# Vision-transformer layer: patch embedding, linear attention, top-two mixture of experts

A Trainium2 kernel in raw Bass, and a series of changes to it. Each change is traced through the code, then its result is given.

The kernel handles 16 images as 8 pairs, each pair in 64 slots: four chunks of 512 tokens times 16 experts. `for_slots` interleaves the experts of pair `m` with the embedding, normalisation and attention of pair `m + 1`, with the middle pairs inside a `Fori` loop. The tensor engine writes eight PSUM banks, Scalar, Vector and Pool split the elementwise work, and SP moves data between HBM and SBUF. Expert products use weights and activations split into a high and a low part, and the two gate shares come from the tanh of half the logit margin. Every buffer is allocated explicitly, and semaphores with running counts order each reader after its writer and each reuse after its last reader.

## The inputs

The reference program's inputs, by name, type and shape:

~~~text
x: float32 [16, 1, 128, 512]
L0_tok_W: float32 [64, 64]
L0_tok_b: float32 [64]
L0_tok_pos_embed: float32 [1, 1024, 64]
L0_attn_Wk: float32 [64, 64]
L0_attn_bk: float32 [64]
L0_attn_Wq: float32 [64, 64]
L0_attn_bq: float32 [64]
L0_attn_Wv: float32 [64, 64]
L0_attn_bv: float32 [64]
L0_attn_Wr: float32 [64, 64]
L0_attn_br: float32 [64]
L0_ffn_gate_w: float32 [64, 16]
L0_ffn_gate_b: float32 [16]
L0_ffn_w1: float32 [16, 64, 128]
L0_ffn_w2: float32 [16, 64, 128]
L0_ffn_w3: float32 [16, 128, 64]
~~~

## The kernel

This version passes the check below. Parts that the changes do not touch are left out, as marked.

~~~python
from contextlib import ExitStack
import concourse.bass as bass
from concourse import mybir
F32 = mybir.dt.float32
F32R = mybir.dt.float32r
U32 = mybir.dt.uint32
ACT = mybir.ActivationFunctionType
ALU = mybir.AluOpType
AX_X = mybir.AxisListType.X
P = 128
IMAGES, MELS, FRAMES = 16, 128, 512
PATCH = 8
E = 64
MP, FP = MELS // PATCH, FRAMES // PATCH
TOKENS = MP * FP
ROWS = TOKENS // E
HEAD = 8
EXPERTS, HIDDEN = 16, 128
EPS = 1e-5
PAIRS = IMAGES // 2
BLOCKS = TOKENS // P
CHUNK = 512
TILES = CHUNK // P
CHUNKS = 2 * TOKENS // CHUNK
SLOTS = CHUNKS * EXPERTS
EPAIRS = EXPERTS // 2
SHIFTED = FRAMES - PATCH + 1
SILUS, HIDS, GATED = 4, 4, 4
EARLY = 2
EMBED, ADD1, ADD_BIAS = 0, (0, 1), (26, 27)
MEAN1, CENTER1, SQUARE1, VAR1, SCALE1 = (7, 9), (8, 9), (9, 11), (10, 12), (10, 11)
QKV = tuple(range(14, 22))
QKV_OUT = QKV
KPART, KTURN, KMAX, KSPREAD, KSUB = (19, 23), 26, 25, 27, (28, 29)
QMAX, QCENTER = (20, 25), (23, 24)
EXPS, KSUM, CONTEXT, CMASK, MIX, MSCALE = 31, 32, 33, 33, 35, 36
QSUM, QSCALE, QTURN = (33, 34), (33, 35), (38, 39)
ATTENDED, ADD2 = (40, 42), (40, 42)
MEAN2, CENTER2, SQUARE2, VAR2, SCALE2 = (41, 42), (41, 44), (42, 47), (45, 47), (46, 49)
ROUTE = {1: 0, 2: 16, 3: 33, 0: 51}
Z_TURN, Z_HI, Z_LO, LOGITS, LOGITS_OUT = 0, 0, 0, 3, 3
TOP, SHARES, GATES, GATES_TURN, GATES_OUT = 4, 5, 6, 8, 8
FOLD = {0: 5, 1: 5, 2: 7, 3: 12}
FINISH = {0: 5, 1: 5, 2: 7, 3: 11}
def vit_kernel(nc, x, tok_w, tok_b, pos, wk, bk, wq, bq, wv, bv, wr, br, gate_w, gate_b, w1, w2, w3, out):
    embed_dram = nc.dram_tensor("embed_scratch", (2, TOKENS, E), F32, kind="Internal").ap()
    gates_dram = nc.dram_tensor("gates_scratch", (2, EXPERTS, CHUNK), F32, kind="Internal").ap()
    with ExitStack() as ctx:
        def sb(name, shape, dt=F32):
            return ctx.enter_context(nc.sbuf_tensor(name, shape, dt))
        def bank(name):
            return ctx.enter_context(nc.psum_tensor(name, [P, 512], F32))
        def sem(name):
            return ctx.enter_context(nc.semaphore(name))
# ... lines 55 to 102 left out
        margin = sb("margin", [P, TILES])
        half_tanh = sb("half_tanh", [P, TILES])
        share = [sb(f"share{n}", [P, TILES]) for n in range(2)]
        hot = [sb(f"hot{n}", [P, TILES, EXPERTS]) for n in range(2)]
        weighted = [sb(f"weighted{n}", [P, TILES, EXPERTS]) for n in range(2)]
        gates = sb("gates", [P, TILES, EXPERTS])
        gatesT = sb("gatesT", [TILES * EXPERTS, P])
        gate_rows = [sb(f"gate_rows{n}", [P, EPAIRS, CHUNK]) for n in range(2)]
        silu = [sb(f"silu{n}", [P, CHUNK]) for n in range(SILUS)]
        hid = [sb(f"hid{n}", [P, CHUNK]) for n in range(HIDS)]
        gated = [sb(f"gated{n}", [P, CHUNK]) for n in range(GATED)]
        acc = [sb(f"acc{n}", [P, CHUNK]) for n in range(2)]
        result = [sb(f"result{n}", [P, TILES, E]) for n in range(2)]
        h1_ps = [bank(f"h1_ps{n}") for n in range(2)]
        h2_ps = [bank(f"h2_ps{n}") for n in range(2)]
        y_ps = bank("y_ps")
        tail_ps = bank("tail_ps")
        att_ps = [bank(f"att_ps{n}") for n in range(2)]
        passed = sem("passed")
        tok_w_loaded = sem("tok_w_loaded")
        embed_in = sem("embed_in")
        small_in = sem("small_in")
        experts_in = sem("experts_in")
        pool_const = sem("pool_const")
        setup_perm = sem("setup_perm")
# ... lines 128 to 192 left out
        gates_stored = sem("gates_stored")
        early_rows_in = [sem(f"early_rows_in{n}") for n in range(2)]
        gate_rows_in = [sem(f"gate_rows_in{n}") for n in range(2)]
        h1_done = sem("h1_done")
        h2_done = sem("h2_done")
        silu_done = sem("silu_done")
        hid_done = sem("hid_done")
        y_done = sem("y_done")
        gated_done = sem("gated_done")
        acc_done = sem("acc_done")
        folded = sem("folded")
        result_ready = sem("result_ready")
        result_out = [sem(f"result_out{n}") for n in range(2)]
        EMBED_DMAS = 1 + 1
        SMALL_DMAS = 8 + 1 + 6 + 2 + 1
        block = ctx.enter_context(nc.Block())
        def reuse(eng, last_use, count):
            if not isinstance(count, int) or count > 0:
                eng.wait_ge(last_use, count)
        def lone_wait(eng, signal, count):
            eng.wait_ge(signal, count)
            eng.sem_inc(passed, 1)
        def before(m, c):
            return (m, c - 1) if c else (m - 1, CHUNKS - 1)
        def projected(m, k):
            c, e = divmod(k, EXPERTS)
            if e % 2 == 0:
                return None
            if e >= 3:
                return m, c, (e - 3) // 2
            started = c > 0 or not isinstance(m, int) or m > 0
            return (*before(m, c), EPAIRS - 1) if started else None
        def place(c):
            t0 = c % (CHUNKS // 2) * TILES
            return c // (CHUNKS // 2), slice(t0, t0 + TILES)
        def split(m, c):
            return CHUNKS * m + (1, 3, 2, 4)[c]
        def uses(m, c):
            return CHUNKS // 2 * m + c // 2 + 1
        def for_slots(eng, attend, experts):
            for k in range(SLOTS):
                attend(0, k)
            for k in range(SLOTS):
                experts(0, k)
                attend(1, k)
            with eng.Fori(1, PAIRS - 1) as m:
                for k in range(SLOTS):
                    experts(m, k)
                    attend(m + 1, k)
            for k in range(SLOTS):
                experts(PAIRS - 1, k)
        def for_routes(m, k, route):
            for c in range(1, CHUNKS):
                if ROUTE[c] <= k < ROUTE[c] + EXPERTS:
                    route(m, c, k - ROUTE[c])
        @block.sync
        def _(sp):
            def load_rows(m):
                for b in range(2):
                    for i in range(PATCH):
                        row = x[2 * m + b, 0, i, :]
                        src = bass.AP(tensor=row.tensor, offset=row.offset,
                                      ap=[[1, PATCH], [PATCH * FRAMES, MP], [1, SHIFTED]])
                        p0 = b * E + i * PATCH
                        sp.dma_start(rows[p0:p0 + PATCH, :, 0:SHIFTED], src).then_inc(rows_in, 16)
            def spread_gates(m, c):
                n, ring = CHUNKS * m + c, c % 2
                lone_wait(sp, gatesT_ready, n + 1)
                sp.dma_start(gates_dram[ring].rearrange("e (t s) -> t e s", s=P),
                             gatesT[:, :]).then_inc(gates_stored, 16)
                lone_wait(sp, gates_stored, 16 * (n + 1))
                if not isinstance(n, int) or n > 1:
                    lone_wait(sp, gated_done, EPAIRS * (n - 1))
                for qs, rows_loaded in ((slice(0, EARLY), early_rows_in), (slice(EARLY, EPAIRS), gate_rows_in)):
                    for half in range(2):
                        src = gates_dram[ring].rearrange("(q a) t -> a q t", a=2)[half, qs]
                        sp.dma_start(gate_rows[ring][half * E:(half + 1) * E, qs, :],
                                     src.partition_broadcast(E)).then_inc(rows_loaded[ring], 16)
            def store(m, c):
                b, blocks = place(c)
                lone_wait(sp, result_ready, CHUNKS * m + c + 1)
                dst = out[2 * m + b, blocks.start * P:blocks.stop * P, :].rearrange("(t s) e -> s t e", s=P)
                sp.dma_start(dst, result[c % 2][:, :, :]).then_inc(result_out[c % 2], 16)
            def store_embedding(m):
                if not isinstance(m, int) or m > 0:
                    lone_wait(sp, attended, 2 * m)
                for u in range(2):
                    lone_wait(sp, emb_ready, 4 * m + 2 * u + 2)
                    for b in range(2):
                        dst = embed_dram[b, u * CHUNK:(u + 1) * CHUNK, :].rearrange("(t s) e -> s t e", s=P)
                        sp.dma_start(dst, emb[:, u * TILES:(u + 1) * TILES, b, :]).then_inc(emb_stored, 16)
            def load_channels(m):
                lone_wait(sp, emb_stored, 64 * (m + 1))
                for b in range(2):
                    sp.dma_start(hx[b * E:(b + 1) * E, :],
                                 embed_dram[b].rearrange("(c r) e -> c (r e)", r=ROWS)).then_inc(hx_in, 16)
            def pair(m, first, rows_left, pairs_left):
                if pairs_left:
                    store_embedding(m + 1)
                    load_channels(m + 1)
                if not first:
                    store(m - 1, 3)
                spread_gates(m, 1)
                if rows_left:
                    load_rows(m + 2)
                store(m, 0)
                spread_gates(m, 2)
                store(m, 1)
                spread_gates(m, 3)
                if pairs_left:
                    spread_gates(m + 1, 0)
                store(m, 2)
            def small(dst, src, loaded=small_in):
                sp.dma_start(dst, src).then_inc(loaded, 16)
            for d in range(2):
                small(tok_w_in[:, d, :], tok_w, tok_w_loaded)
            load_rows(0)
            small(emb_bias[:, :], tok_b.partition_broadcast(P), embed_in)
            small(pos_tok[:, :, :], pos[0].rearrange("(t s) e -> s t e", s=P), embed_in)
            for n, w in enumerate((wq, wk, wv, wr)):
                for d in range(2):
                    small(proj_in[:, n, d, :], w)
            store_embedding(0)
            for n, bias in enumerate((bq, bk, bv)):
# ... lines 317 to 323 left out
            for ring, w in enumerate((w1, w2)):
                for d in range(2):
                    raw = gate_rows[ring][d * E:(d + 1) * E, 0:4, :].rearrange("p a (b h) -> p (a b) h", h=HIDDEN)
                    sp.dma_start(raw, w.rearrange("e d h -> d e h")).then_inc(experts_in, 16)
            sp.dma_start(w3_sb[:, :, :], w3.rearrange("e h d -> h e d")).then_inc(experts_in, 16)
            load_rows(1)
            sp.wait_ge(experts_ready, 2)
            spread_gates(0, 0)
            pair(0, True, True, True)
            with sp.Fori(1, PAIRS - 2) as m:
                pair(m, False, True, True)
            pair(PAIRS - 2, False, False, True)
            pair(PAIRS - 1, False, False, False)
            store(PAIRS - 1, 3)
            for n in range(2):
                sp.wait_ge(result_out[n], 16 * PAIRS * CHUNKS // 2)
        @block.gpsimd
        def _(pool):
            gp = nc.gpsimd
            gp.memset(ident[:, :], 0.0).then_inc(pool_const, 1)
            gp.memset(fold[:, :], 0.0).then_inc(pool_const, 1)
            gp.memset(head_mask[:, :], 1.0).then_inc(pool_const, 1)
            gp.memset(ones[:, :], 1.0).then_inc(pool_const, 1)
            gp.memset(minus_half[:, :], -0.5).then_inc(pool_const, 1)
            gp.iota(expert_id[:, :], [[1, EXPERTS]], base=0, channel_multiplier=0,
                    allow_small_or_imprecise_dtypes=True).then_inc(pool_const, 1)
            pool.wait_ge(pool_const, 6)
            gp.affine_select(out=ident[:, :], in_=ident[:, :], compare_op=ALU.not_equal, fill=1.0,
                             base=0, pattern=[[-1, P]], channel_multiplier=1).then_inc(pool_const, 1)
            gp.affine_select(out=fold[:, :], in_=fold[:, :], compare_op=ALU.not_equal, fill=1.0,
                             base=0, pattern=[[-1, E]], channel_multiplier=1).then_inc(pool_const, 1)
            hm = head_mask[:, :].rearrange("p (g j) -> p g j", j=HEAD)
            gp.affine_select(out=hm, in_=hm, compare_op=ALU.is_ge, fill=0.0,
                             base=0, pattern=[[-HEAD, P // HEAD], [0, HEAD]], channel_multiplier=1).then_inc(pool_const, 1)
            pool.wait_ge(pool_const, 9)
            gp.affine_select(out=fold[:, :], in_=fold[:, :], compare_op=ALU.not_equal, fill=1.0,
                             base=-E, pattern=[[-1, E]], channel_multiplier=1).then_inc(pool_const, 1)
            gp.affine_select(out=hm, in_=hm, compare_op=ALU.is_ge, fill=0.0,
                             base=HEAD - 1, pattern=[[HEAD, P // HEAD], [0, HEAD]], channel_multiplier=-1).then_inc(pool_const, 1)
            hx_groups = hx[:, :].rearrange("p (g e) -> p g e", e=E)
            emb_groups = emb[:, :, :, :].rearrange("p t b e -> p (t b) e")
            h2_groups = h2[:, :, :, :].rearrange("p t b e -> p (t b) e")
            z_groups = z[:, :, :, :].rearrange("p t b e -> p (t b) e")
            q_heads = qkv[:, :, 0:P].rearrange("p t (g j) -> p t g j", j=HEAD)
            def norm_center(ln, m, u, dst, src):
                half = slice(u * BLOCKS, (u + 1) * BLOCKS)
                pool.wait_ge(mean_ready[ln], 2 * m + u + 1)
                mean = stats[ln][1][:, half].unsqueeze(2).broadcast_to([P, BLOCKS, E])
                gp.tensor_tensor(dst[:, half], src[:, half], mean, ALU.subtract).then_inc(centered[ln], 1)
            def norm_scale(ln, m, u, data):
                half = slice(u * BLOCKS, (u + 1) * BLOCKS)
                pool.wait_ge(var_ready[ln], 2 * m + u + 1)
                gp.tensor_tensor(stats[ln][4][:, half], stats[ln][3][:, half], minus_half[:, :],
                                 ALU.pow).then_inc(rstd_ready[ln], 1)
                pool.wait_ge(rstd_ready[ln], 2 * m + u + 1)
                rstd = stats[ln][4][:, half].unsqueeze(2).broadcast_to([P, BLOCKS, E])
                gp.tensor_tensor(data[:, half], data[:, half], rstd, ALU.mult).then_inc(normed[ln], 1)
            def attend(m, k):
                if k in CENTER1:
                    norm_center(0, m, CENTER1.index(k), hx_groups, hx_groups)
                if k in ADD_BIAS:
                    u = ADD_BIAS.index(k)
                    half = slice(u * BLOCKS, (u + 1) * BLOCKS)
                    if isinstance(m, int) and m == 0:
                        pool.wait_ge(small_in, 16 * SMALL_DMAS)
                    pool.wait_ge(emb_stored, 64 * (m + 1))
                    gp.tensor_tensor(emb_groups[:, half], emb_groups[:, half],
                                     out_bias[:, :].unsqueeze(1).broadcast_to([P, BLOCKS, E]), ALU.add).then_inc(bias_added, 1)
                if k in SCALE1:
                    norm_scale(0, m, SCALE1.index(k), hx_groups)
                if k in QKV_OUT and QKV_OUT.index(k) % 2 == 0:
                    t = QKV_OUT.index(k)
                    if isinstance(m, int) and m == 0 and t == 0:
                        pool.wait_ge(small_in, 16 * SMALL_DMAS)
                    pool.wait_ge(qkv_copied, BLOCKS // 2 * m + t // 2 + 1)
                    gp.tensor_tensor(qkv[:, t, :], qkv[:, t, :], qkv_bias[:, :, :, :].rearrange("p n d e -> p (n d e)"),
                                     ALU.add).then_inc(qkv_even, 1)
                for slots, signal, per_head, done in ((QCENTER, qmax_ready, qmax, q_shifted), (QSCALE, qinv_ready, qinv, q_ready)):
                    if k in slots:
                        u = slots.index(k)
                        half = slice(u * TILES, (u + 1) * TILES)
                        pool.wait_ge(signal, 2 * m + u + 1)
                        gp.tensor_tensor(q_heads[:, half], q_heads[:, half],
                                         per_head[:, half, :].unsqueeze(3).broadcast_to([P, TILES, P // HEAD, HEAD]),
                                         ALU.subtract if slots is QCENTER else ALU.mult).then_inc(done, 1)
                if k == KSUM:
                    pool.wait_ge(k_exp, m + 1)
                    reuse(pool, mix_ps_ready, m)
                    gp.tensor_tensor(ksum[:, :, :], qkv[:, 0:TILES, P:2 * P], qkv[:, TILES:BLOCKS, P:2 * P],
                                     ALU.add).then_inc(ksum_ready, 1)
                    pool.wait_ge(ksum_ready, 3 * m + 1)
                    gp.tensor_tensor(ksum[:, 0:2, :], ksum[:, 0:2, :], ksum[:, 2:4, :], ALU.add).then_inc(ksum_ready, 1)
                    pool.wait_ge(ksum_ready, 3 * m + 2)
                    gp.tensor_tensor(ksum[:, 0, :], ksum[:, 0, :], ksum[:, 1, :], ALU.add).then_inc(ksum_ready, 1)
                if k in CENTER2:
                    reuse(pool, z_turned, 2 * m)
                    norm_center(1, m, CENTER2.index(k), z_groups, h2_groups)
                if k in SCALE2:
                    norm_scale(1, m, SCALE2.index(k), z_groups)
            def accumulate(m, c, q):
                n = CHUNKS * m + c
                pool.wait_ge(gated_done, EPAIRS * n + q + 1)
                if q > 1:
                    pool.wait_ge(acc_done, (EPAIRS - 1) * n + q - 1)
                gp.tensor_tensor(acc[c % 2][:, :], acc[c % 2][:, :], gated[q % GATED][:, :],
                                 ALU.add).then_inc(acc_done, 1)
            def experts(m, k):
                at = projected(m, k)
                if at and at[2] > 0:
                    accumulate(*at)
            for_slots(pool, attend, experts)
            accumulate(PAIRS - 1, CHUNKS - 1, EPAIRS - 1)
        @block.scalar
        def _(act):
            sc = nc.scalar
            def route(m, c, step):
                n = CHUNKS * m + c
                b, blocks = place(c)
                if step == Z_HI:
                    if c < CHUNKS // 2:
                        act.wait_ge(z_turned, 2 * m + c + 1)
                        for i in range(2):
                            reuse(act, h2_done, EXPERTS * (n + 2 * i - CHUNKS + 1) if not isinstance(m, int) or m > 0 else 0)
                            img = slice(i * E, (i + 1) * E)
                            sc.activation(zs[c + 2 * i][img, :], tail_ps[img, :], ACT.Copy).then_inc(z_hi, 1)
                    reuse(act, result_ready, n - CHUNKS + 1)
                    sc.activation(residual[c][:, :, :], h2[:, blocks, b, :], ACT.Copy).then_inc(residual_kept, 1)
                if step == SHARES:
                    act.wait_ge(margin_ready, n + 1)
                    reuse(act, shares_ready, 2 * n)
                    sc.activation(half_tanh[:, :], margin[:, :], ACT.Tanh, scale=0.5).then_inc(tanh_ready, 1)
                if step == GATES_OUT:
                    act.wait_ge(gates_turned, n + 1)
                    reuse(act, gates_stored, 16 * n)
                    sc.activation(gatesT[:, :], tail_ps[0:TILES * EXPERTS, 0:P], ACT.Copy).then_inc(gatesT_ready, 1)
            def attend(m, k):
                if k in SQUARE1:
                    u = SQUARE1.index(k)
                    half = slice(u * CHUNK, (u + 1) * CHUNK)
                    act.wait_ge(centered[0], 2 * m + u + 1)
                    reuse(act, sq_sum_done[1], 2 * (m - 1) + u + 1 if not isinstance(m, int) or m > 0 else 0)
                    sc.activation(squares[:, half], hx[:, half], ACT.Square).then_inc(squared[0], 1)
                if k in QKV_OUT and QKV_OUT.index(k) % 2 == 0:
                    t = QKV_OUT.index(k)
                    act.wait_ge(qkv_ps_ready, BLOCKS * m + t + 1)
                    reuse(act, q_turned, 2 * m)
                    sc.activation(qkv[:, t, :], att_ps[0][:, 0:3 * P], ACT.Copy).then_inc(qkv_copied, 1)
                if k == EXPS:
                    act.wait_ge(k_shifted, 2 * m + 2)
                    sc.activation(qkv[:, :, P:2 * P], qkv[:, :, P:2 * P], ACT.Exp).then_inc(k_exp, 1)
                    act.wait_ge(q_shifted, 2 * m + 2)
                    sc.activation(qkv[:, :, 0:P], qkv[:, :, 0:P], ACT.Exp).then_inc(q_exp, 1)
                if k in QTURN:
                    u = QTURN.index(k)
                    act.wait_ge(q_turned, 2 * m + u + 1)
                    reuse(act, attended, 2 * m)
                    sc.activation(qsT[:, u * CHUNK:(u + 1) * CHUNK], att_ps[u][:, :], ACT.Copy).then_inc(qsT_ready, 1)
                if k in SQUARE2:
                    u = SQUARE2.index(k)
                    act.wait_ge(centered[1], 2 * m + u + 1)
                    sc.activation(squares[:, u * CHUNK:(u + 1) * CHUNK],
                                  z[:, u * TILES:(u + 1) * TILES, :, :].rearrange("p t b e -> p (t b e)"),
                                  ACT.Square).then_inc(squared[1], 1)
                if k >= ROUTE[0]:
                    route(m, 0, k - ROUTE[0])
            def experts(m, k):
                g = SLOTS * m + k
                act.wait_ge(h1_done, g + 1)
                reuse(act, hid_done, g - SILUS + 1)
                sc.activation(silu[k % SILUS][:, :], h1_ps[k % 2][:, :], ACT.Silu).then_inc(silu_done, 1)
                for_routes(m, k, route)
# ... lines 495 to 503 left out
        def _(dve):
# ... lines 505 to 515 left out
            for d in range(2):
                ve.tensor_copy(tok_w_both[d * E:(d + 1) * E, d * E:(d + 1) * E],
                               att_ps[0][d * E:(d + 1) * E, 0:E]).then_inc(setup_done, 1)
            dve.wait_ge(embed_in, 16 * EMBED_DMAS)
            ve.tensor_tensor(pos_tok[:, :, :], pos_tok[:, :, :],
                             emb_bias[:, :].unsqueeze(1).broadcast_to([P, BLOCKS, E]), ALU.add).then_inc(positions_ready, 1)
            def setup_rest():
                dve.wait_ge(small_in, 16 * SMALL_DMAS)
                ve.tensor_copy(gate_split[:, 0, :], gate_in[:, :]).then_inc(split_hi, 1)
                dve.wait_ge(split_hi, 1)
                ve.tensor_tensor(gate_split[:, 1, :], gate_in[:, :], gate_split[:, 0, :].bitcast(F32), ALU.subtract).then_inc(setup_done, 1)
                dve.wait_ge(setup_turned, 2)
                turned = tail_ps[:, 0:4 * E].rearrange("p (n e) -> p n e", n=4)
                for d in range(2):
                    ve.tensor_copy(proj[d * E:(d + 1) * E, :, d * E:(d + 1) * E],
                                   turned[d * E:(d + 1) * E]).then_inc(setup_done, 1)
            def split_low(n):
                hi, lo = ((w1_hi, w1_lo), (w2_hi, w2_lo))[n]
                dve.wait_ge(experts_in, 16 * 5)
                dve.wait_ge(experts_hi, n + 1)
                raw = gate_rows[n][:, 0:4, :].rearrange("p a (b h) -> p (a b) h", h=HIDDEN)
                ve.tensor_tensor(lo[:, :, :], raw, hi[:, :, :].bitcast(F32), ALU.subtract).then_inc(experts_ready, 1)
            def norm_sum(ln, m, u, data):
                half = slice(u * BLOCKS, (u + 1) * BLOCKS)
                ve.tensor_reduce(stats[ln][0][:, half], data[:, half], AX_X, ALU.add).then_inc(sum_done[ln], 1)
                dve.wait_ge(sum_done[ln], 2 * m + u + 1)
                ve.tensor_scalar(stats[ln][1][:, half], stats[ln][0][:, half], 1.0 / E, None, ALU.mult).then_inc(mean_ready[ln], 1)
            def norm_var(ln, m, u):
                half = slice(u * BLOCKS, (u + 1) * BLOCKS)
                dve.wait_ge(squared[ln], 2 * m + u + 1)
                ve.tensor_reduce(stats[ln][2][:, half], squares[:, u * CHUNK:(u + 1) * CHUNK].rearrange("p (g e) -> p g e", e=E),
                                 AX_X, ALU.add).then_inc(sq_sum_done[ln], 1)
                dve.wait_ge(sq_sum_done[ln], 2 * m + u + 1)
                ve.tensor_scalar(stats[ln][3][:, half], stats[ln][2][:, half], 1.0 / E, EPS,
                                 ALU.mult, ALU.add).then_inc(var_ready[ln], 1)
            def wait_qkv(m, u):
                dve.wait_ge(qkv_even, BLOCKS // 2 * m + TILES // 2 * (u + 1))
                dve.wait_ge(qkv_odd, BLOCKS // 2 * m + TILES // 2 * (u + 1))
            def attend(m, k):
                if k in ADD1:
# ... lines 556 to 561 left out
                    for b in range(2):
                        ve.tensor_tensor(emb[:, half, b, :],
                                         att_ps[u][:, :].rearrange("p (t b e) -> p t b e", t=TILES, b=2)[:, :, b, :],
                                         pos_tok[:, half, :], ALU.add).then_inc(emb_ready, 1)
                if k in MEAN1:
                    dve.wait_ge(hx_in, 32 * (m + 1))
# ... lines 568 to 570 left out
                if k in QKV_OUT and QKV_OUT.index(k) % 2 == 1:
# ... lines 572 to 574 left out
                    ve.tensor_tensor(qkv[:, t, :], att_ps[1][:, 0:3 * P], qkv_bias[:, :, :, :].rearrange("p n d e -> p (n d e)"),
                                     ALU.add).then_inc(qkv_odd, 1)
                if k in KPART:
                    u = KPART.index(k)
# ... lines 579 to 586 left out
                if k == KMAX:
                    dve.wait_ge(kpart_turned, m + 1)
                    ve.tensor_reduce(kmax[:, :], att_ps[0][:, 0:2 * P], AX_X, ALU.max).then_inc(kmax_ready, 1)
                    dve.wait_ge(kmax_ready, m + 1)
                    ve.tensor_scalar(kdiag[:, :], ident[:, :], kmax[:, 0:1], None, ALU.mult).then_inc(kdiag_ready, 1)
                if k in KSUB:
                    u = KSUB.index(k)
                    half = keys[:, u * TILES:(u + 1) * TILES]
                    dve.wait_ge(kmax_spread, m + 1)
                    ve.tensor_tensor(half, half, att_ps[1][:, 0:P].unsqueeze(1).broadcast_to([P, TILES, P]),
                                     ALU.subtract).then_inc(k_shifted, 1)
                if k in QSUM:
                    u = QSUM.index(k)
                    half = slice(u * TILES, (u + 1) * TILES)
                    dve.wait_ge(q_exp, m + 1)
                    ve.tensor_reduce(qsum[:, half, :], q_heads[:, half], AX_X, ALU.add).then_inc(qsum_ready, 1)
                    dve.wait_ge(qsum_ready, 2 * m + u + 1)
                    ve.reciprocal(qinv[:, half, :], qsum[:, half, :]).then_inc(qinv_ready, 1)
# ... lines 605 to 607 left out
                if k == MSCALE:
                    dve.wait_ge(mix_ps_ready, m + 1)
                    ve.reciprocal(kinv[:, :], att_ps[1][:, P:P + 1]).then_inc(kinv_ready, 1)
                    dve.wait_ge(kinv_ready, m + 1)
                    ve.tensor_scalar(mix[:, :], att_ps[1][:, 0:P], kinv[:, 0:1], None, ALU.mult).then_inc(mix_ready, 1)
                if k in ADD2:
                    u = ADD2.index(k)
# ... lines 615 to 618 left out
                    for b in range(2):
                        ve.tensor_tensor(h2[:, half, b, :],
                                         att_ps[u][:, :].rearrange("p (t b e) -> p t b e", t=TILES, b=2)[:, :, b, :],
                                         emb[:, half, b, :], ALU.add).then_inc(h2_ready, 1)
                if k in MEAN2:
                    dve.wait_ge(h2_ready, 4 * m + 2 * MEAN2.index(k) + 2)
                    norm_sum(1, m, MEAN2.index(k), h2_groups)
                if k in VAR2:
                    norm_var(1, m, VAR2.index(k))
                if k >= ROUTE[0]:
                    route(m, 0, k - ROUTE[0])
            def route(m, c, step):
                n = CHUNKS * m + c
                if step in (Z_LO, Z_LO + 1) and c < CHUNKS // 2:
                    i = step - Z_LO
                    img, other = slice(i * E, (i + 1) * E), slice((1 - i) * E, (2 - i) * E)
                    dve.wait_ge(z_hi, CHUNKS * m + 2 * c + i + 1)
                    ve.tensor_tensor(zs[c + 2 * i][other, :], tail_ps[img, :], zs[c + 2 * i][img, :].bitcast(F32),
                                     ALU.subtract).then_inc(z_split, 1)
                if step == LOGITS_OUT:
                    dve.wait_ge(logits_ps_ready, n + 1)
                    parts = tail_ps[:, 0:TILES * 2 * EXPERTS].rearrange("p (t h e) -> p t h e", h=2, e=EXPERTS)
                    ve.tensor_tensor(logits_lo[:, :, :], parts[:, :, 1, :],
                                     gate_bias[:, :].unsqueeze(1).broadcast_to([P, TILES, EXPERTS]),
                                     ALU.add).then_inc(logits_lo_ready, 1)
                    dve.wait_ge(logits_lo_ready, n + 1)
                    ve.tensor_tensor(logits[:, :, :], parts[:, :, 0, :], logits_lo[:, :, :], ALU.add).then_inc(logits_ready, 1)
                if step == TOP:
                    lone_wait(dve, logits_ready, n + 1)
                    for j in range(TILES):
                        ve.max(top[:, j, :], logits[:, j, :]).then_inc(top_ready, 1)
                    dve.wait_ge(top_ready, TILES * (n + 1))
                    reuse(dve, tanh_ready, n)
                    ve.tensor_tensor(margin[:, :], top[:, :, 0], top[:, :, 1], ALU.subtract).then_inc(margin_ready, 1)
                    for j in range(TILES):
                        ve.max_index(top_id[:, j, :], top[:, j, :], logits[:, j, :]).then_inc(top_id_ready, 1)
                if step == SHARES:
                    dve.wait_ge(top_id_ready, TILES * (n + 1))
                    for r in range(2):
# ... lines 658 to 661 left out
                    for r in range(2):
                        ve.tensor_scalar(share[r][:, :], half_tanh[:, :], 0.5 - r, 0.5, ALU.mult, ALU.add).then_inc(shares_ready, 1)
                if step == GATES:
                    dve.wait_ge(hot_ready, 2 * (n + 1))
# ... lines 666 to 672 left out
                    ve.tensor_tensor(gates[:, :, :], weighted[0][:, :, :], weighted[1][:, :, :],
                                     ALU.add).then_inc(gates_ready, 1)
            def weigh(m, c, q):
                n = CHUNKS * m + c
                others = EPAIRS - 1
                dve.wait_ge(y_done, EPAIRS * n + q + 1)
                if q in (0, EARLY):
                    dve.wait_ge((gate_rows_in if q else early_rows_in)[c % 2], 32 * uses(m, c))
                if q == 0:
                    reuse(dve, folded, n - 1)
                    dst = acc[c % 2]
                else:
                    reuse(dve, acc_done, others * n + q - GATED if q > GATED else others * (n - 1) + min(q + GATED, q % GATED + 4))
                    dst = gated[q % GATED]
                ve.tensor_tensor(dst[:, :], y_ps[:, :], gate_rows[c % 2][:, q, :], ALU.mult).then_inc(gated_done, 1)
            def finish(m, c):
                dve.wait_ge(folded, CHUNKS * m + c + 1)
                reuse(dve, result_out[c % 2], 16 * (uses(m, c) - 1))
                ve.tensor_tensor(result[c % 2][:, :, :], tail_ps[:, 0:TILES * E].rearrange("p (t e) -> p t e", e=E),
                                 residual[c][:, :, :], ALU.add).then_inc(result_ready, 1)
            def experts(m, k):
                c, e = divmod(k, EXPERTS)
                g = SLOTS * m + k
                started = c > 0 or not isinstance(m, int) or m > 0
                dve.wait_ge(silu_done, g + 1)
                dve.wait_ge(h2_done, g + 1)
                reuse(dve, y_done, SLOTS // 2 * m + (k - HIDS) // 2 + 1)
                ve.tensor_tensor(hid[k % HIDS][:, :], silu[k % SILUS][:, :], h2_ps[k % 2][:, :], ALU.mult).then_inc(hid_done, 1)
                if at := projected(m, k):
                    weigh(*at)
                if e == FINISH[c] and started:
                    finish(*before(m, c))
                for_routes(m, k, route)
            def attend_first(m, k):
                attend(m, k)
                if isinstance(m, int) and m == 0 and k == VAR1[0]:
                    setup_rest()
                if isinstance(m, int) and m == 0 and k in (KSUB[1], QTURN[1]):
                    split_low((KSUB[1], QTURN[1]).index(k))
            for_slots(dve, attend_first, experts)
            weigh(PAIRS - 1, CHUNKS - 1, EPAIRS - 1)
            finish(PAIRS - 1, CHUNKS - 1)
        @block.tensor
        def _(pe):
            te = nc.tensor
            samples = rows[:, :, :].rearrange("p m f -> p (m f)")
            pe.wait_ge(pool_const, 11)
            pe.wait_ge(setup_perm, 1)
            te.transpose(att_ps[0][:, 0:E], tok_w_perm[:, :], ident[0:E, 0:E]).then_inc(setup_turned, 1)
            pe.wait_ge(setup_done, 2)
            def setup_rest():
                pe.wait_ge(small_in, 16 * SMALL_DMAS)
                for n in range(4):
                    mm = te.transpose(tail_ps[:, n * E:(n + 1) * E], proj_in[:, n, :, :].rearrange("o d c -> o (d c)"),
                                      ident[0:E, 0:E])
                mm.then_inc(setup_turned, 1)
                pe.wait_ge(setup_done, 5)
            def attend(m, k):
                if k == EMBED:
                    reuse(pe, h2_ready, 4 * m)
                    lone_wait(pe, rows_in, 16 * 2 * PATCH * (m + 1))
                    for t in range(BLOCKS):
                        cols = samples[:, PATCH * P * t:PATCH * (P * (t + 1) - 1) + 1:PATCH]
                        mm = te.matmul(att_ps[t // TILES][:, t % TILES * P:(t % TILES + 1) * P], cols, tok_w_both[:, :],
                                       start=True, stop=True)
                        if t % TILES == TILES - 1:
                            mm.then_inc(emb_ps_ready, 1)
                if k in QKV:
                    t = QKV.index(k)
                    pe.wait_ge(normed[0], 2 * m + t // TILES + 1)
                    if t >= 2:
                        pe.wait_ge((qkv_copied, qkv_odd)[t % 2], BLOCKS // 2 * m + t // 2)
                    te.matmul(att_ps[t % 2][:, 0:3 * P], hx[:, t * P:(t + 1) * P],
                              proj[:, 0:3, :].rearrange("p n o -> p (n o)"), start=True, stop=True).then_inc(qkv_ps_ready, 1)
                if k == KTURN:
                    pe.wait_ge(kpart_ready, 2 * m + 2)
                    for u in range(2):
                        mm = te.transpose(att_ps[0][:, u * P:(u + 1) * P], kpart[:, u, :], ident[:, :])
                    mm.then_inc(kpart_turned, 1)
                if k == KSPREAD:
                    pe.wait_ge(kdiag_ready, m + 1)
                    te.matmul(att_ps[1][:, 0:P], ones[:, :], kdiag[:, :], start=True, stop=True).then_inc(kmax_spread, 1)
                if k == CONTEXT:
                    pe.wait_ge(k_exp, m + 1)
                    for t in range(BLOCKS):
                        mm = te.matmul(att_ps[0][:, 0:P], qkv[:, t, 2 * P:3 * P], qkv[:, t, P:2 * P],
                                       start=(t == 0), stop=(t == BLOCKS - 1))
                    mm.then_inc(ctx_ps_ready, 1)
                if k == MIX:
                    pe.wait_ge(ctx_ready, m + 1)
                    te.matmul(att_ps[1][:, 0:P], ctxT[:, :], proj[:, 3, :], start=True, stop=True)
                    pe.wait_ge(ksum_ready, 3 * (m + 1))
                    te.matmul(att_ps[1][:, P:P + 1], ksum[:, 0, :], ones[:, 0:1],
                              start=True, stop=True).then_inc(mix_ps_ready, 1)
                if k in QTURN:
                    u = QTURN.index(k)
                    pe.wait_ge(q_ready, 2 * m + u + 1)
                    pe.wait_ge(mix_ready, m + 1)
                    for j in range(TILES):
                        mm = te.transpose(att_ps[u][:, j * P:(j + 1) * P], qkv[:, u * TILES + j, 0:P], ident[:, :])
                    mm.then_inc(q_turned, 1)
                if k in ATTENDED:
                    u = ATTENDED.index(k)
                    pe.wait_ge(qsT_ready, 2 * m + u + 1)
                    for j in range(TILES):
                        t = u * TILES + j
                        o = att_ps[u][:, j * P:(j + 1) * P]
                        te.matmul(o, qsT[:, t * P:(t + 1) * P], mix[:, :], start=True, stop=False)
                        mm = te.matmul(o, hx[:, t * P:(t + 1) * P], ident[:, :], start=False, stop=True)
                    mm.then_inc(attended, 1)
                if k >= ROUTE[0]:
                    route(m, 0, k - ROUTE[0])
            def route(m, c, step):
# ... lines 786 to 797 left out
                if step == LOGITS:
                    pe.wait_ge(z_split, split(m, c + 2 if c < 2 else c))
                    if c >= CHUNKS // 2:
                        pe.wait_ge(gatesT_ready, n)
# ... lines 802 to 805 left out
                if step == GATES_TURN:
                    if c > 0:
                        reuse(pe, result_ready, n - 1)
                    lone_wait(pe, gates_ready, n + 1)
                    te.transpose(tail_ps[0:TILES * EXPERTS, 0:P], gates[:, :, :].rearrange("p t e -> p (t e)"),
                                 ident[:, :]).then_inc(gates_turned, 1)
# ... lines 812 to 826 left out
            def experts(m, k):
                c, e = divmod(k, EXPERTS)
                n, g = CHUNKS * m + c, SLOTS * m + k
                started = c > 0 or not isinstance(m, int) or m > 0
                if e == 0:
                    pe.wait_ge(z_split, split(m, c))
                    if isinstance(m, int) and m == 0 and c == 0:
                        pe.wait_ge(experts_ready, 2)
                        pe.wait_ge(experts_in, 16 * 5)
                for hi, lo, banks, reader, done in ((w1_hi, w1_lo, h1_ps, silu_done, h1_done),
                                                    (w2_hi, w2_lo, h2_ps, hid_done, h2_done)):
                    reuse(pe, reader, g - 1)
                    te.matmul(banks[k % 2][:, :], hi[:, e, :], zs[c][:, :], start=True, stop=False)
                    te.matmul(banks[k % 2][:, :], lo[:, e, :], zs[c][:, :], start=False, stop=True).then_inc(done, 1)
                if at := projected(m, k):
                    project(*at)
                if e == FOLD[c] and started:
                    if c < CHUNKS - 1:
                        fold_sum(*before(m, c), logits_ready, n + 2)
                    else:
                        fold_sum(*before(m, c), gatesT_ready, n + 1 if isinstance(m, int) and m == PAIRS - 1 else n + 2)
                for_routes(m, k, route)
            def attend_first(m, k):
                if isinstance(m, int) and m == 0 and k == QKV[0]:
                    setup_rest()
                attend(m, k)
# ... lines 853 to 855 left out
_INS = ["x", "L0_tok_W", "L0_tok_b", "L0_tok_pos_embed", "L0_attn_Wk", "L0_attn_bk", "L0_attn_Wq", "L0_attn_bq",
        "L0_attn_Wv", "L0_attn_bv", "L0_attn_Wr", "L0_attn_br", "L0_ffn_gate_w", "L0_ffn_gate_b",
        "L0_ffn_w1", "L0_ffn_w2", "L0_ffn_w3"]
def kernel(**inputs):
# ... lines 860 to 864 left out
    for name in _INS:
        a = np.ascontiguousarray(inputs[name])
        arrays[f"in_{name}"] = a
        args.append(nc.dram_tensor(f"in_{name}", a.shape, mybir.dt.from_np(a.dtype), kind="ExternalInput").ap())
    out = nc.dram_tensor("out_0", (IMAGES, TOKENS, E), F32, kind="ExternalOutput").ap()
# ... lines 870 to 873 left out
~~~

## The check

Each version is built for the chip and then run in the instruction-level simulator with its race detector on. The run must end, and the outputs must be finite and agree with the reference within bounds. A version can fail by a data race (a PSUM bank conflict among them), a semaphore race, a deadlock, NaN or inf, wrong values, a read of memory that it has not written, or a refusal by the build. The simulator fills memory that was never written with NaN and refuses most reads of bytes that still belong to an earlier tile.

## Change 1, to the kernel above

~~~diff
--- before.py
+++ after.py
@@ -112,6 +112,7 @@
         hid = [sb(f"hid{n}", [P, CHUNK]) for n in range(HIDS)]
         gated = [sb(f"gated{n}", [P, CHUNK]) for n in range(GATED)]
         acc = [sb(f"acc{n}", [P, CHUNK]) for n in range(2)]
+        row_ids = sb("row_ids", [P, CHUNKS * TILES], U32)
         result = [sb(f"result{n}", [P, TILES, E]) for n in range(2)]
         h1_ps = [bank(f"h1_ps{n}") for n in range(2)]
         h2_ps = [bank(f"h2_ps{n}") for n in range(2)]
@@ -202,6 +203,8 @@
         acc_done = sem("acc_done")
         folded = sem("folded")
         result_ready = sem("result_ready")
+        rows_named = sem("rows_named")
+        rows_taken = sem("rows_taken")
         result_out = [sem(f"result_out{n}") for n in range(2)]
         EMBED_DMAS = 1 + 1
         SMALL_DMAS = 8 + 1 + 6 + 2 + 1
@@ -268,11 +271,6 @@
                         src = gates_dram[ring].rearrange("(q a) t -> a q t", a=2)[half, qs]
                         sp.dma_start(gate_rows[ring][half * E:(half + 1) * E, qs, :],
                                      src.partition_broadcast(E)).then_inc(rows_loaded[ring], 16)
-            def store(m, c):
-                b, blocks = place(c)
-                lone_wait(sp, result_ready, CHUNKS * m + c + 1)
-                dst = out[2 * m + b, blocks.start * P:blocks.stop * P, :].rearrange("(t s) e -> s t e", s=P)
-                sp.dma_start(dst, result[c % 2][:, :, :]).then_inc(result_out[c % 2], 16)
             def store_embedding(m):
                 if not isinstance(m, int) or m > 0:
                     lone_wait(sp, attended, 2 * m)
@@ -290,18 +288,13 @@
                 if pairs_left:
                     store_embedding(m + 1)
                     load_channels(m + 1)
-                if not first:
-                    store(m - 1, 3)
                 spread_gates(m, 1)
                 if rows_left:
                     load_rows(m + 2)
-                store(m, 0)
                 spread_gates(m, 2)
-                store(m, 1)
                 spread_gates(m, 3)
                 if pairs_left:
                     spread_gates(m + 1, 0)
-                store(m, 2)
             def small(dst, src, loaded=small_in):
                 sp.dma_start(dst, src).then_inc(loaded, 16)
             for d in range(2):
@@ -334,9 +327,6 @@
                 pair(m, False, True, True)
             pair(PAIRS - 2, False, False, True)
             pair(PAIRS - 1, False, False, False)
-            store(PAIRS - 1, 3)
-            for n in range(2):
-                sp.wait_ge(result_out[n], 16 * PAIRS * CHUNKS // 2)
         @block.gpsimd
         def _(pool):
             gp = nc.gpsimd
@@ -427,12 +417,32 @@
                     pool.wait_ge(acc_done, (EPAIRS - 1) * n + q - 1)
                 gp.tensor_tensor(acc[c % 2][:, :], acc[c % 2][:, :], gated[q % GATED][:, :],
                                  ALU.add).then_inc(acc_done, 1)
+            def store(m, c):
+                n = CHUNKS * m + c
+                lone_wait(pool, result_ready, n + 1)
+                for j in range(TILES):
+                    t = c * TILES + j
+                    gp.indirect_dma_start(out.rearrange("i n e -> (i n) e"),
+                                          bass.IndirectOffsetOnAxis(ap=row_ids[:, t:t + 1], axis=0),
+                                          result[c % 2][:, j, :], None, engine_sem=rows_taken).then_inc(result_out[c % 2], 16)
+                if c == CHUNKS - 1:
+                    lone_wait(pool, rows_taken, CHUNKS * TILES * (m + 1))
+                    gp.tensor_scalar(row_ids[:, :], row_ids[:, :], 2.0 * TOKENS, None, ALU.add).then_inc(rows_named, 1)
+                    lone_wait(pool, rows_named, m + 2)
             def experts(m, k):
+                c, e = divmod(k, EXPERTS)
                 at = projected(m, k)
                 if at and at[2] > 0:
                     accumulate(*at)
+                if e == FINISH[c] and (c > 0 or not isinstance(m, int) or m > 0):
+                    store(*before(m, c))
+            gp.iota(row_ids[:, :], [[P, CHUNKS * TILES]], base=0, channel_multiplier=1).then_inc(rows_named, 1)
+            pool.wait_ge(rows_named, 1)
             for_slots(pool, attend, experts)
             accumulate(PAIRS - 1, CHUNKS - 1, EPAIRS - 1)
+            store(PAIRS - 1, CHUNKS - 1)
+            for n in range(2):
+                pool.wait_ge(result_out[n], 16 * TILES * PAIRS * CHUNKS // 2)
         @block.scalar
         def _(act):
             sc = nc.scalar
@@ -687,7 +697,7 @@
                 ve.tensor_tensor(dst[:, :], y_ps[:, :], gate_rows[c % 2][:, q, :], ALU.mult).then_inc(gated_done, 1)
             def finish(m, c):
                 dve.wait_ge(folded, CHUNKS * m + c + 1)
-                reuse(dve, result_out[c % 2], 16 * (uses(m, c) - 1))
+                reuse(dve, result_out[c % 2], 16 * TILES * (uses(m, c) - 1))
                 ve.tensor_tensor(result[c % 2][:, :, :], tail_ps[:, 0:TILES * E].rearrange("p (t e) -> p t e", e=E),
                                  residual[c][:, :, :], ALU.add).then_inc(result_ready, 1)
             def experts(m, k):
~~~

The change moves the output stores from SP's plain DMAs to Pool's indirect scatters, whose row numbers sit in `row_ids` and are advanced once per pair after a `lone_wait` on `rows_taken`. Two things are to be checked: whether `rows_taken` at its awaited count means every scatter has finished reading `row_ids`, and whether Pool's wait on `result_ready` in `store` always gets its increment from `finish`.

`store` issues four scatters per chunk, each with `.then_inc(result_out[c % 2], 16)` and `engine_sem=rows_taken`. For pair 0, `CHUNKS * TILES * (m + 1)` is 16, one count per scatter. The Trainium skill's page "DMA: Bandwidth & Descriptors" puts the end of a transfer at the full 16 on its completion semaphore, here `result_out`. One count per scatter on another semaphore is the issuing engine's signal and shows no transfer finished.

At `gp.tensor_scalar(row_ids[:, :]` in `store(0, 3)`, Pool also holds `result_ready`. Its third count came from `finish(0, 2)`, which required `result_out[0]` at 16 * 4 * (2 - 1) = 64, the scatters of chunk 0. The scatters of chunk 2 read columns 8 to 11 and carry that semaphore on to 128, which Pool does not await. The add rewrites those columns unordered with their reads.

The `result_ready` wait is sound. `store` and `finish` use the same `FINISH[c]` test, the finished chunk's last `accumulate` ran at `e == 1`, and each `finish` adds one. The data race on `row_ids` remains.

Verdict: it fails with a data race.

Result: the version failed with a data race.

~~~text
RaceCondition: Single-core race (core 0)
WRITE(row_ids) without proper synchronization with prior op READ(row_ids) that updates result_out0 to 80, but this WRITE only waited on result_out0 >= 64.
Prior Instruction I-721 :  PL DMACopy out=[dt.float32@out_0_set:[[64, 16384], [1, 64]]] in=[dt.float32@result0_set:[[256, 128], [1, 64]], dt.uint32@row_ids_set+8:[[16, 128], [1, 1]], R[Pool_last_index_719]] queue=qPoolDynamic mode=Copy oob_is_err=True cce_op=AluOpType.bypass single_packet=False ant_dge_precooked=False  update:S[result_out0]+=16 update:S[rows_taken]++1
[cut]
~~~

## Change 2, to the kernel above

~~~diff
--- before.py
+++ after.py
@@ -112,6 +112,7 @@
         hid = [sb(f"hid{n}", [P, CHUNK]) for n in range(HIDS)]
         gated = [sb(f"gated{n}", [P, CHUNK]) for n in range(GATED)]
         acc = [sb(f"acc{n}", [P, CHUNK]) for n in range(2)]
+        row_ids = sb("row_ids", [P, CHUNKS * TILES], U32)
         result = [sb(f"result{n}", [P, TILES, E]) for n in range(2)]
         h1_ps = [bank(f"h1_ps{n}") for n in range(2)]
         h2_ps = [bank(f"h2_ps{n}") for n in range(2)]
@@ -202,6 +203,8 @@
         acc_done = sem("acc_done")
         folded = sem("folded")
         result_ready = sem("result_ready")
+        rows_named = sem("rows_named")
+        rows_taken = sem("rows_taken")
         result_out = [sem(f"result_out{n}") for n in range(2)]
         EMBED_DMAS = 1 + 1
         SMALL_DMAS = 8 + 1 + 6 + 2 + 1
@@ -268,11 +271,6 @@
                         src = gates_dram[ring].rearrange("(q a) t -> a q t", a=2)[half, qs]
                         sp.dma_start(gate_rows[ring][half * E:(half + 1) * E, qs, :],
                                      src.partition_broadcast(E)).then_inc(rows_loaded[ring], 16)
-            def store(m, c):
-                b, blocks = place(c)
-                lone_wait(sp, result_ready, CHUNKS * m + c + 1)
-                dst = out[2 * m + b, blocks.start * P:blocks.stop * P, :].rearrange("(t s) e -> s t e", s=P)
-                sp.dma_start(dst, result[c % 2][:, :, :]).then_inc(result_out[c % 2], 16)
             def store_embedding(m):
                 if not isinstance(m, int) or m > 0:
                     lone_wait(sp, attended, 2 * m)
@@ -290,18 +288,13 @@
                 if pairs_left:
                     store_embedding(m + 1)
                     load_channels(m + 1)
-                if not first:
-                    store(m - 1, 3)
                 spread_gates(m, 1)
                 if rows_left:
                     load_rows(m + 2)
-                store(m, 0)
                 spread_gates(m, 2)
-                store(m, 1)
                 spread_gates(m, 3)
                 if pairs_left:
                     spread_gates(m + 1, 0)
-                store(m, 2)
             def small(dst, src, loaded=small_in):
                 sp.dma_start(dst, src).then_inc(loaded, 16)
             for d in range(2):
@@ -334,9 +327,6 @@
                 pair(m, False, True, True)
             pair(PAIRS - 2, False, False, True)
             pair(PAIRS - 1, False, False, False)
-            store(PAIRS - 1, 3)
-            for n in range(2):
-                sp.wait_ge(result_out[n], 16 * PAIRS * CHUNKS // 2)
         @block.gpsimd
         def _(pool):
             gp = nc.gpsimd
@@ -427,12 +417,33 @@
                     pool.wait_ge(acc_done, (EPAIRS - 1) * n + q - 1)
                 gp.tensor_tensor(acc[c % 2][:, :], acc[c % 2][:, :], gated[q % GATED][:, :],
                                  ALU.add).then_inc(acc_done, 1)
+            def store(m, c):
+                n = CHUNKS * m + c
+                pool.wait_ge(result_ready, n + 1)
+                for j in range(TILES):
+                    t = c * TILES + j
+                    gp.indirect_dma_start(out.rearrange("i n e -> (i n) e"),
+                                          bass.IndirectOffsetOnAxis(ap=row_ids[:, t:t + 1], axis=0),
+                                          result[c % 2][:, j, :], None).then_inc(result_out[c % 2], 16)
+                if c == CHUNKS - 1:
+                    for ring in range(2):
+                        lone_wait(pool, result_out[ring], 16 * TILES * CHUNKS // 2 * (m + 1))
+                    gp.tensor_scalar(row_ids[:, :], row_ids[:, :], 2.0 * TOKENS, None, ALU.add).then_inc(rows_named, 1)
+                    lone_wait(pool, rows_named, m + 2)
             def experts(m, k):
+                c, e = divmod(k, EXPERTS)
                 at = projected(m, k)
                 if at and at[2] > 0:
                     accumulate(*at)
+                if e == FINISH[c] and (c > 0 or not isinstance(m, int) or m > 0):
+                    store(*before(m, c))
+            gp.iota(row_ids[:, :], [[P, CHUNKS * TILES]], base=0, channel_multiplier=1).then_inc(rows_named, 1)
+            pool.wait_ge(rows_named, 1)
             for_slots(pool, attend, experts)
             accumulate(PAIRS - 1, CHUNKS - 1, EPAIRS - 1)
+            store(PAIRS - 1, CHUNKS - 1)
+            for n in range(2):
+                pool.wait_ge(result_out[n], 16 * TILES * PAIRS * CHUNKS // 2)
         @block.scalar
         def _(act):
             sc = nc.scalar
@@ -687,7 +698,7 @@
                 ve.tensor_tensor(dst[:, :], y_ps[:, :], gate_rows[c % 2][:, q, :], ALU.mult).then_inc(gated_done, 1)
             def finish(m, c):
                 dve.wait_ge(folded, CHUNKS * m + c + 1)
-                reuse(dve, result_out[c % 2], 16 * (uses(m, c) - 1))
+                reuse(dve, result_out[c % 2], 16 * TILES * (uses(m, c) - 1))
                 ve.tensor_tensor(result[c % 2][:, :, :], tail_ps[:, 0:TILES * E].rearrange("p (t e) -> p t e", e=E),
                                  residual[c][:, :, :], ALU.add).then_inc(result_ready, 1)
             def experts(m, k):
~~~

The change moves the output stores from SP's plain DMAs to Pool's indirect scatters, and advances their `row_ids` once per pair after waits on both `result_out` semaphores. Two things are to be checked: whether Pool's wait on `result_ready` holds back every scatter that reads `result`, and whether the `result_out` waits order the scatters' reads of `row_ids` before `tensor_scalar` overwrites them.

`finish` on the Vector engine writes `result[c % 2]` and adds one to `result_ready` per chunk; `store` on Pool waits for `n + 1` ahead of its loop of four scatters. By the Trainium skill's page "DMA: Bandwidth & Descriptors", a DMA's semaphore wait is taken on the issuing sequencer before dispatch, so all four scatters stand behind it. In the other direction `finish` waits for `16 * TILES * (uses(m, c) - 1)`, which is 64 for each earlier use of that ring, matching four scatters of 16.

Per pair each ring carries two chunks, so 2 * 4 * 16 = 128 increments, and `16 * TILES * CHUNKS // 2 * (m + 1)` is 128 * (m + 1). Scatters of the next pair come later in Pool's program, so the count is reached only when every scatter issued so far has completed. Both rings are awaited before `gp.tensor_scalar`, so all 16 columns of `row_ids` have been read.

`rows_named` is 1 after `gp.iota` and `m + 2` after this update, and `lone_wait` holds later scatters behind it. Adding 2048 moves the rows by exactly two images.

Verdict: it passes the check.

Result: the version passed the check.

## Change 3, on top of change 2

~~~diff
--- before.py
+++ after.py
@@ -424,12 +424,11 @@
                     t = c * TILES + j
                     gp.indirect_dma_start(out.rearrange("i n e -> (i n) e"),
                                           bass.IndirectOffsetOnAxis(ap=row_ids[:, t:t + 1], axis=0),
-                                          result[c % 2][:, j, :], None).then_inc(result_out[c % 2], 16)
+                                          result[c % 2][:, j, :], None, engine_sem=rows_taken).then_inc(result_out[c % 2], 16)
                 if c == CHUNKS - 1:
-                    for ring in range(2):
-                        lone_wait(pool, result_out[ring], 16 * TILES * CHUNKS // 2 * (m + 1))
+                    pool.wait_ge(rows_taken, CHUNKS * TILES * (m + 1))
                     gp.tensor_scalar(row_ids[:, :], row_ids[:, :], 2.0 * TOKENS, None, ALU.add).then_inc(rows_named, 1)
-                    lone_wait(pool, rows_named, m + 2)
+                    pool.wait_ge(rows_named, m + 2)
             def experts(m, k):
                 c, e = divmod(k, EXPERTS)
                 at = projected(m, k)
~~~

The change gives each scatter `engine_sem=rows_taken`, replaces the two `result_out` waits before the `row_ids` update with one on `rows_taken`, and makes that wait and the `rows_named` wait plain `wait_ge` calls. Two things are to be checked: whether the `rows_taken` wait keeps `tensor_scalar` behind every scatter's read of `row_ids`, and whether the `rows_named` wait keeps later scatters behind that write.

The scatter for column `t` reads `row_ids[:, t:t + 1]` and carries two signals, `engine_sem=rows_taken` and `.then_inc(result_out[c % 2], 16)`. For pair 0, `pool.wait_ge(rows_taken, CHUNKS * TILES * (m + 1))` asks for 16 counts from 16 scatters, one each. By the Trainium skill's page "DMA: Bandwidth & Descriptors", a transfer issued by Pool is finished when its completion semaphore has its full 16. One engine count per scatter is no such total.

The version it starts from waited, for pair 0, for 128 on each `result_out`; both waits are gone. Before this update Pool now learns of `result_out[0]` only through the waits in `finish`, and `finish(0, 2)` required just 64 there. The four scatters of chunk 2, which raise it from 64 to 128, may still be open when `gp.tensor_scalar` rewrites all 16 columns.

The `rows_named` wait holds: `gp.iota` gives 1 and each update one more, so `m + 2` stands between the write and later scatters. It does nothing for the reads before that write, so `row_ids` has a data race.

Verdict: it fails with a data race.

Result: the version failed with a data race.

~~~text
RaceCondition: Single-core race (core 0)
WRITE(row_ids) without proper synchronization with prior op READ(row_ids) that updates result_out0 to 80, but this WRITE only waited on result_out0 >= 64.
Prior Instruction I-718 :  PL DMACopy out=[dt.float32@out_0_set:[[64, 16384], [1, 64]]] in=[dt.float32@result0_set:[[256, 128], [1, 64]], dt.uint32@row_ids_set+8:[[16, 128], [1, 1]], R[Pool_last_index_716]] queue=qPoolDynamic mode=Copy oob_is_err=True cce_op=AluOpType.bypass single_packet=False ant_dge_precooked=False  update:S[result_out0]+=16 update:S[rows_taken]++1
[cut]
~~~

## Change 4, to the kernel above

~~~diff
--- before.py
+++ after.py
@@ -707,8 +707,6 @@
                 attend(m, k)
                 if isinstance(m, int) and m == 0 and k == VAR1[0]:
                     setup_rest()
-                if isinstance(m, int) and m == 0 and k in (KSUB[1], QTURN[1]):
-                    split_low((KSUB[1], QTURN[1]).index(k))
             for_slots(dve, attend_first, experts)
             weigh(PAIRS - 1, CHUNKS - 1, EPAIRS - 1)
             finish(PAIRS - 1, CHUNKS - 1)
@@ -726,7 +724,7 @@
                     mm = te.transpose(tail_ps[:, n * E:(n + 1) * E], proj_in[:, n, :, :].rearrange("o d c -> o (d c)"),
                                       ident[0:E, 0:E])
                 mm.then_inc(setup_turned, 1)
-                pe.wait_ge(setup_done, 5)
+                pe.wait_ge(setup_done, 4)
             def attend(m, k):
                 if k == EMBED:
                     reuse(pe, h2_ready, 4 * m)
~~~

The change removes the Vector engine's two calls of `split_low` and lowers the tensor engine's wait on `setup_done` in `setup_rest` from 5 to 4. Two things are to be checked: whether `setup_done` at 4 covers every setup write that the tensor engine goes on to read, and whether `experts_ready` reaches 2 with `w1_lo` and `w2_lo` written before the expert matmuls read them.

The Vector engine raises `setup_done` in this order: two copies into `tok_w_both`, the subtraction into `gate_split[:, 1, :]`, then the `proj` copies for `d` = 0 and `d` = 1. That makes 2 + 1 + 2 = 5, and 4 is reached after the first `proj` copy. At slot 14 the tensor engine passes `pe.wait_ge(setup_done, 4)` and issues the `QKV` matmul, which reads `proj[:, 0:3, :]` on all 128 partitions. The upper half, `proj[E:2 * E, :, E:2 * E]`, comes from the fifth increment. The matmul's other wait, `normed[0]` at 1, rests on statistics taken in `attend`, which `attend_first` runs before `setup_rest()`. The read of `proj` therefore races with the second copy.

A second fault lies at `experts_ready`. Each `split_low` call wrote one of `w1_lo` and `w2_lo` and added one count, and both calls are removed, so the waits for 2 lose that source. The tensor engine comes to its wait in `experts(0, 0)`, after all 64 attention slots of pair 0, so the race at slot 14 is met first.

Verdict: it fails with a data race.

Result: the version failed with a data race.

~~~text
RaceCondition: Single-core race (core 0)
READ(proj) without proper synchronization with prior op WRITE(proj) which is DVE instruction #20, but this READ is only synchronized with DVE instructions through #19.
Prior Instruction I-2196 : DVE TensorCopy out=[dt.float32@proj_set+32832:[[512, 64], [128, 4], [1, 64]]] in=[dt.float32@tail_ps_set+32768:[[512, 64], [1, 256]]]  update:S[setup_done]++1
Current Instruction I-4397 :  PE Matmult wait:S[normed0]>=1 out=[dt.float32@att_ps0_set:[[512, 128], [1, 384]]] in=[dt.float32@proj_set:[[512, 128], [1, 384]], dt.float32@hx_set:[[1024, 128], [1, 128]]] start_tensor_calc=True stop_tensor_calc=True tile_size=(128, 128) tile_position=(0, 0)  update:S[qkv_ps_ready]++1
~~~
